# A change to a kernel

A Trainium2 kernel in raw Bass. Each change is traced through the code before it is run; then its result is given, and at the end why.

## The inputs

From the reference program:

~~~python
kernel_name = 'mk_prb_d1_jaxref_r4_eef77a'
_drawn_inputs = setup_inputs
def setup_inputs(seed: int=0):
    np.random.seed(seed)
    _w = jnp.asarray
    def _L0_attn_setup():
        import jax, jax.numpy as jnp
        import numpy as np
        B, T, D, H = (2, 512, 256, 16)
        DH = D // H
        ROPE_BASE = 10000.0
        def _rope(Xh, cos, sin):
            x0 = Xh[..., 0::2]
            x1 = Xh[..., 1::2]
            r0 = cos * x0 - sin * x1
            r1 = sin * x0 + cos * x1
            return jnp.stack((r0, r1), axis=-1).reshape(Xh.shape)
        key = jax.random.key(seed)
        ks = jax.random.split(key, 5)
        s = 1.0 / np.sqrt(D)
        return {'X': jax.random.normal(ks[0], (B, T, D), dtype=jnp.float32), 'W_q': jax.random.normal(ks[1], (D, D), dtype=jnp.float32) * s, 'W_k': jax.random.normal(ks[2], (D, D), dtype=jnp.float32) * s, 'W_v': jax.random.normal(ks[3], (D, D), dtype=jnp.float32) * s, 'W_o': jax.random.normal(ks[4], (D, D), dtype=jnp.float32) * s}
    _L0_attn_in = _L0_attn_setup()
    def _L0_ffn_setup():
        import jax, jax.numpy as jnp
        import numpy as np
        FP8_E4M3_MAX = 448.0
        def fake_quant_fp8(t):
            amax = jnp.max(jnp.abs(t))
            scale = FP8_E4M3_MAX / jnp.maximum(amax, 1e-12)
            q = (t * scale).astype(jnp.float8_e4m3fn).astype(jnp.float32)
            return q / scale
        key = jax.random.key(seed)
        k1, k2, k3 = jax.random.split(key, 3)
        d_in, d_out = (256, 256)
        x = jax.random.normal(k1, (4, 2048, d_in), dtype=jnp.float32)
        weight = jax.random.normal(k2, (d_out, d_in), dtype=jnp.float32) * (1.0 / np.sqrt(d_in))
        bias = jax.random.normal(k3, (d_out,), dtype=jnp.float32) * 0.01
        return {'x': x, 'weight': weight, 'bias': bias}
    _L0_ffn_in = _L0_ffn_setup()
    _d = {'L0_attn_X': _L0_attn_in['X'], 'L0_attn_W_q': _L0_attn_in['W_q'], 'L0_attn_W_k': _L0_attn_in['W_k'], 'L0_attn_W_v': _L0_attn_in['W_v'], 'L0_attn_W_o': _L0_attn_in['W_o'], 'L0_ffn_weight': _L0_ffn_in['weight'], 'L0_ffn_bias': _L0_ffn_in['bias']}
    _x0 = _d['L0_attn_X']
    _d['L0_attn_X'] = jax.random.normal(jax.random.fold_in(jax.random.key(seed), 1), (8, 512, 256), dtype=_x0.dtype)
    del _x0
    return _d
def setup_inputs(seed=0):
    import zlib
    import numpy as np
    out = dict(_drawn_inputs(seed))
    spreads = {}
    factors = {'L0_ffn_bias': 8.0}
    for name, (base, spread) in spreads.items():
        noise = np.random.default_rng([zlib.crc32(name.encode()), seed]).standard_normal(out[name].shape)
        drawn = base * np.exp(spread * noise) if base else spread * noise
        out[name] = jnp.asarray(drawn.astype(out[name].dtype))
    for name, factor in factors.items():
        out[name] = (out[name] * factor).astype(out[name].dtype)
    return out
~~~

## The kernel

This version passes the check below. Parts that the changes do not touch are left out, as marked.

~~~python
from contextlib import ExitStack
import numpy as np
import concourse.bass as bass
from concourse import mybir
F32 = mybir.dt.float32
BF16 = mybir.dt.bfloat16
U32 = mybir.dt.uint32
ALU = mybir.AluOpType
ACT = mybir.ActivationFunctionType
AX = mybir.AxisListType
P = 128
NB, T, D = 8, 512, 256
H, DH = 16, 16
J = DH // 2
NQ = T // P
NC = D // P
HG = 4
NG = H // HG
SLOTS = 5 * NG
PAIR = 2 * T
SCALE = float(DH) ** -0.5
EPS = 1e-5
# ... lines 23 to 26 left out
ROWS = 6 * DH
SHIFT = 2
# ... lines 29 to 33 left out
MISC = [(0, "mt", 1), (0, "qk", 0), (1, "v", 0), (2, "qk", 1), (4, "v", 1), (4, "o", 0),
        (5, "qk", 2), (6, "o", 1), (7, "qk", 3), (8, "o", 2), (8, "o", 3), (10, "at", 0), (11, "mt", 0),
        (12, "fin", 0), (13, "at", 1), (14, "fin", 1), (15, "at", 2), (16, "fin", 2), (17, "at", 3),
        (19, "fin", 3)]
SHARED_BANK = {(kind, k): i % 2 for i, (_, kind, k) in enumerate(MISC)}
HALVES = 2 * SLOTS
ST_BANK = [i % 3 for i in range(HALVES - 1)] + [1]
ST_BEFORE = [max(j for j in range(-HALVES, i) if ST_BANK[j % HALVES] == ST_BANK[i]) for i in range(HALVES)]
# ... lines 42 to 51 stand in the diff
    if u < 4:
        return [(2 * (u - 2) + half, 3, 0), (2 * (u - 2) + half, 1, P)]
    return [(2 * half + i, 2, 2 * P * i) for i in range(2)]
def attention_ffn_block(nc, x, wq, wk, wv, wo, wf, bias, cos, sin, out):
    with ExitStack() as ctx:
        def sb(name, shape, dt=F32):
            return ctx.enter_context(nc.sbuf_tensor(name, shape, dt))
        def pb(name, shape):
            return ctx.enter_context(nc.psum_tensor(name, shape, F32))
        def sem(name):
            return ctx.enter_context(nc.semaphore(name))
        wq_sb = sb("wq_sb", [P, NC, 2, P])
        wk_sb = sb("wk_sb", [P, NC, 2, P])
        wv_sb = sb("wv_sb", [P, NC, D])
        wo_sb = sb("wo_sb", [P, NC, D])
        wf_sb = sb("wf_sb", [P, NC, D])
        wf_q = sb("wf_q", [P, NC, D], BF16)
        bias_sb = sb("bias_sb", [P, D])
        cos_sb = sb("cos_sb", [P, T])
        sin_sb = sb("sin_sb", [P, T])
        ident = sb("ident", [P, P])
        ones2 = sb("ones2", [2, P])
        causal = sb("causal", [P, T])
        xnT = sb("xnT", [P, NC, NB * T])
        xn_v = sb("xn_v", [P, NC, T])
        q_st = sb("q_st", [P, 2, H, T], BF16)
        k_st = sb("k_st", [P, 2, H, T], BF16)
        v_sb = sb("v_sb", [P, NQ, H, 2 * DH])
        prob = [sb(f"prob{u}", [P, PAIR]) for u in range(5)]
        heads = sb("heads", [P, NG, T])
        prod = sb("prod", [P, 4, T])
        rot = sb("rot", [P, 2, T])
        rem = sb("rem", [P, 2, T])
        parts = sb("parts", [P, 2, 3, 2, T], BF16)
        scratch = sb("scratch", [P, 2, T], BF16)
        rowmax = sb("rowmax", [P, H * NQ])
        shift = sb("shift", [H * NQ // 2, SHIFT, P], BF16)
        rden = sb("rden", [P, H])
        attn = sb("attn", [P, NQ, D])
        attnT = sb("attnT", [P, 2, NC, P])
        x_res = sb("x_res", [P, NQ, D])
# ... lines 93 to 102 stand in the diff
        amax_d = sb("amax_d", [2, 2])
        amax_b = sb("amax_b", [P, 2])
        inv = sb("inv", [P, 2])
        scale = sb("scale", [P, 2])
        unscale = sb("unscale", [P, 2])
        both = sb("both", [P, 1])
        x_all = q_st[:, :, :, :].rearrange("p a h t -> p (a h t)").bitcast(F32).rearrange(
            "p (b n d) -> p b n d", b=NB, n=NQ)
        xn = [prob[i][:, :].rearrange("p (n d) -> p n d", n=NQ) for i in range(2)]
        qv = sb("qv", [P, NC * T])
        qe = sb("qe", [P, NC * T])
        st_ps = [pb(f"st_ps{i}", [P, T]) for i in range(3)]
        s_ps = [pb(f"s_ps{i}", [P, T]) for i in range(2)]
        o_ps = pb("o_ps", [P, T])
        m_ps = [pb(f"m_ps{i}", [P, T]) for i in range(2)]
        shared = {(kind, k): m_ps[bank] for (kind, k), bank in SHARED_BANK.items()}
# ... lines 119 to 124 stand in the diff
        res_in = sem("res_in")
        parts_out = sem("parts_out")
        stack_in = [sem(f"stack_in{g}") for g in range(NG)]
        shift_out = [sem(f"shift_out{i}") for i in range(2)]
        shift_in = [sem(f"shift_in{i}") for i in range(2)]
        y_out = sem("y_out")
# ... lines 131 to 137 stand in the diff
        xn_turned = sem("xn_turned")
        xnT_copied = sem("xnT_copied")
# ... lines 140 to 145 stand in the diff
        pv_done = sem("pv_done")
        exp_done = sem("exp_done")
        max_done = sem("max_done")
        roped = sem("roped")
# ... lines 150 to 160 left out
        agg_begun = sem("agg_begun")
        rotated = sem("rotated")
        hi_done = sem("hi_done")
        rem_done = sem("rem_done")
        mid_done = sem("mid_done")
        low_done = sem("low_done")
# ... lines 167 to 172 left out
        reader = {"qk": (roped, 4), "v": (v_copied, 2), "o": (normed, 4), "at": (at_copied, 4),
                  "fin": (fin_done, 4), "mt": (shift_done, 2)}
        ahead = {"qk": (2,) * 4, "v": (0,) * 2, "o": (-1,) * 4, "at": (-1,) * 4, "fin": (-1,) * 4, "mt": (1, 0)}
        def work(stages):
            stage_of = {2: 1, 1: 2, 0: 3, -1: 4}
            return [(s, kind, k) for s, kind, k in MISC if stage_of[ahead[kind][k]] in stages]
        block = ctx.enter_context(nc.Block())
# ... lines 180 to 186 stand in the diff
            with eng.Fori(0, (LOOP[1] - LOOP[0]) // 2) as i:
                iteration(2 * i + LOOP[0], 0, every, every)
                iteration(2 * i + LOOP[0] + 1, 1, every, every)
            iteration(6, 0, {2, 3, 4}, every)
            iteration(7, 1, {3, 4}, {2, 3, 4})
# ... lines 192 to 213 stand in the diff
                if 4 in stages:
                    wait_past(eng, y_out, 16 * (b - 1))
                    eng.dma_start(x_res[:, :, :], x[bass.ds(b - 1, 1)].rearrange("a (n p) d -> p (a n) d", p=P))\
                       .then_inc(res_in, 16)
                if 3 in stages and 2 in stages:
# ... lines 219 to 251 stand in the diff
                row = 0
                for run_ in runs:
                    rows = DH * len(run_)
                    eng.dma_start(dst[row:row + rows, par, h0:h0 + HG, :],
                                  src[DH * run_[0]:DH * run_[0] + rows, h0:h0 + HG, :]).then_inc(stack_in[g], 16)
                    row += rows
            def shift_rows(n, par, half_):
                eng.wait_ge(shift_done, 2 * n + half_ + 1)
                eng.dma_start(shift_dram[half_].rearrange("t a n -> a t n"), shift[:, :, :])\
                   .then_inc(shift_out[half_], 16)
                eng.wait_ge(shift_out[half_], 16 * (n + 1))
                h0 = half_ * (H // 2)
# ... lines 264 to 288 stand in the diff
                    u = s % 5
                    if u < 2:
                        ap, pat = prob[u].rearrange("p (h q) -> p h q", h=2)[:, :, 0:P], [[0, 2], [1, P]]
                    elif u < 4:
# ... lines 293 to 295 left out
                        ap, pat = prob[u].rearrange("p (h q) -> p h q", h=4)[:, :, 0:P], [[0, 4], [1, P]]
                    eng.wait_ge(exp_done, HALVES * b + 2 * (s + 1))
# ... lines 298 to 326 stand in the diff
                            eng.tensor_tensor(x_res[:, :, :], x_res[:, :, :],
                                              bias_sb[:, None, :].to_broadcast([P, NQ, D]), ALU.add)\
                               .then_inc(res_done, 1)
                        if s == 4:
                            eng.wait_ge(qc_done, b)
                            eng.tensor_tensor(qv[:, :], qv[:, :], qe[:, :], ALU.add).then_inc(qw_done, 1)
                        if s == 5:
                            eng.wait_ge(qw_done, b)
# ... lines 335 to 389 stand in the diff
            eng.wait_ge(wquant, 5)
            eng.tensor_scalar(scale[:, :], inv[:, :], FP8_MAX, None, ALU.mult).then_inc(wquant, 1)
# ... lines 392 to 413 stand in the diff
                    eng.wait_ge(s_full, BANKS * (b + 1) + f + 1)
                    if f == 0:
                        wait_past(eng, full["mt"], 2 * b + 1)
                    if f == BANKS // 2:
                        wait_past(eng, full["mt"], 2 * b + 2)
                    eng.sem_inc(max_begun)
                    for h, qb, col in MAX_BANKS[m]:
                        e = (2 * pair + h) * NQ + qb
                        w = P * (qb + 1)
# ... lines 423 to 438 stand in the diff
                    eng.wait_ge(full["o"], 4 * (b - 1) + qb + 1)
                    wait_past(eng, normed, 4 * (b - 1) + qb)
                    eng.reciprocal(rden[:, :, None], o[:, :, DH:DH + 1]).then_inc(recip_done, 1)
                    eng.wait_ge(recip_done, 4 * (b - 1) + qb + 1)
                    if qb == 0:
                        wait_past(eng, full["at"], 4 * (b - 1))
                    eng.tensor_tensor(attn[:, qb, :].rearrange("p (h w) -> p h w", h=H), o[:, :, 0:DH],
                                      rden[:, :, None].to_broadcast([P, H, DH]), ALU.mult).then_inc(normed, 1)
                def finish(qb):
                    bank = shared["fin", qb]
                    eng.wait_ge(full["fin"], 4 * (b - 1) + qb + 1)
# ... lines 450 to 454 left out
                def split_max(i):
                    bank = shared["mt", i]
# ... lines 457 to 459 left out
                    eng.wait_ge(full["mt"], c + 1)
                    wait_past(eng, shift_out[1 - i], 16 * (n + i))
                    eng.tensor_scalar(shift[:, 0, :], bank[0:rows, 0:P], -1.0, None, ALU.mult).then_inc(shift_hi, 1)
                    eng.wait_ge(shift_hi, c + 1)
                    eng.scalar_tensor_tensor(out=shift[:, 1, :], in0=bank[0:rows, 0:P], scalar=-1.0,
                                             in1=shift[:, 0, :], op0=ALU.mult, op1=ALU.subtract)\
                       .then_inc(shift_done, 1)
                for s in range(SLOTS):
                    if 2 in stages:
# ... lines 469 to 475 stand in the diff
                        eng.wait_ge(qv_done, b)
                        eng.tensor_scalar(qe[:, :].bitcast(U32), qv[:, :].bitcast(U32), 0x7F800000, None,
                                          ALU.bitwise_and).then_inc(qe_done, 1)
                    if s == 3 and 4 in stages:
                        eng.wait_ge(qe_done, b)
                        eng.tensor_scalar(qe[:, :], qe[:, :], 2.0 ** -6, 1.5 * 2.0 ** 20, ALU.max, ALU.mult)\
                           .then_inc(qc_done, 1)
# ... lines 483 to 505 stand in the diff
                        eng.wait_ge(pv_done, 12 * b + 3 * (g - 1) + (1, 1, 2, 2, 3)[u])
                    for half in range(2):
                        eng.wait_ge(st_full, 2 * (SLOTS * b + s) + half + 1)
                        eng.activation(prob[u][:, half * T:(half + 1) * T], st_ps[ST_BANK[2 * s + half]][:, :],
                                       ACT.Exp, scale=SCALE).then_inc(exp_done, 1)
                def copy_v(i):
                    bank = shared["v", i]
                    eng.wait_ge(full["v"], 2 * b + i + 1)
                    if i == 0:
                        wait_past(eng, pv_done, 12 * b)
                    eng.copy(v_sb[:, 2 * i:2 * i + 2, :, 0:DH],
                             bank[:, :].rearrange("p (k h w) -> p k h w", k=2, h=H)).then_inc(v_copied, 1)
                def copy_heads(bb, g):
                    eng.wait_ge(pv_done, 12 * bb + 3 * (g + 1))
                    if g == 0:
                        wait_past(eng, full["o"], 4 * bb)
                    eng.copy(heads[:, g, :], o_ps[:, :]).then_inc(heads_copied, 1)
                def copy_at(qb):
                    bank = shared["at", qb]
                    eng.wait_ge(full["at"], 4 * (b - 1) + qb + 1)
                    wait_past(eng, full["fin"], 4 * (b - 1) + max(qb - 1, 0))
                    eng.copy(attnT[:, qb % 2, :, :], bank[:, 0:D].rearrange("p (c n) -> p c n", c=NC))\
                       .then_inc(at_copied, 1)
                for s in range(SLOTS):
                    if 3 in stages:
                        exp(s)
                    if 4 in stages and s == 0:
                        wait_past(eng, xq_done, b - 1)
                        eng.mul(qv[:, :].rearrange("p (c t) -> p c t", c=NC),
                                xnT[:, :, bass.ds((b - 1) * T, T)], scale[:, 0:1]).then_inc(qv_done, 1)
                    if 4 in stages and s == 2:
                        copy_heads(b - 1, NG - 1)
                    for slot, kind, k in work(stages):
                        if slot == s and kind in ("v", "at"):
                            {"v": copy_v, "at": copy_at}[kind](k)
                    if 3 in stages and s in (7, 12, 17):
# ... lines 542 to 570 stand in the diff
                def scores(s):
                    g, u = divmod(s, 5)
                    if u == 0 and g % 2 == 0:
                        eng.wait_ge(shift_in[g // 2], 16 * (b + 1))
                    for half in range(2):
                        i = 2 * s + half
                        wait_past(eng, exp_done, HALVES * b + ST_BEFORE[i] + 1)
                        for j, kb, col in unit_parts(u, half):
                            h = g * HG + j
                            mm = eng.matmul(st_ps[ST_BANK[i]][:, col:col + T - kb * P],
                                            k_st[0:ROWS + SHIFT, par, h, kb * P:(kb + 1) * P],
                                            q_st[0:ROWS + SHIFT, par, h, kb * P:T], start=True, stop=True)
                        mm.then_inc(st_full, 1)
                        if half == 0 and 2 in stages:
                            scores_for_max(2 * s)
                def scores_for_max(f):
                    pair, m = divmod(f, len(MAX_BANKS))
                    if f % (BANKS // NG) == 0:
                        g = f // (BANKS // NG)
                        eng.wait_ge(stack_in[g], 16 * 6 * (n + 1))
                    wait_past(eng, max_done, ITEMS * n + (ITEMS_UP_TO[f - 2] if f >= 2 else ITEMS_UP_TO[f - 2] - ITEMS))
                    for i, qb, col in MAX_BANKS[m]:
                        h = 2 * pair + i
                        mm = eng.matmul(s_ps[f % 2][:, col:col + (qb + 1) * P],
# ... lines 595 to 607 stand in the diff
                        eng.wait_ge(xnv_in, 16 * (b + 1))
                    for t in range(2):
                        for c in range(NC):
                            mm = eng.matmul(bank[:, t * D:(t + 1) * D],
                                            xn_v[:, c, (2 * i + t) * P:(2 * i + t + 1) * P],
                                            wv_sb[:, c, :], start=(c == 0), stop=(c == NC - 1))
                    return mm
                def turn_heads(qb):
                    bank = shared["o", qb]
                    eng.wait_ge(heads_copied, 4 * b)
                    for g in range(NG):
                        mm = eng.transpose(bank[:, g * P:(g + 1) * P], heads[:, g, qb * P:(qb + 1) * P],
                                           ident[:, :])
                    return mm
                def turn_attn(qb):
                    bank = shared["at", qb]
                    eng.wait_ge(normed, 4 * (b - 1) + qb + 1)
                    for c in range(NC):
                        mm = eng.transpose(bank[:, c * P:(c + 1) * P], attn[:, qb, c * P:(c + 1) * P],
                                           ident[:, :])
                    return mm
                def outputs(qb):
                    bank = shared["fin", qb]
# ... lines 631 to 640 left out
                def turn_max(i):
                    bank = shared["mt", i]
                    eng.wait_ge(max_done, ITEMS * (b + ahead["mt"][i]) + ITEMS // 2 * (i + 1))
                    return eng.transpose(bank[0:H * NQ // 2, 0:P],
                                         rowmax[:, H * NQ // 2 * i:H * NQ // 2 * (i + 1)], ident[:, :])
                def pv(bb, g, step):
                    for kb in ((0,), (1, 3), (2,))[step]:
# ... lines 648 to 651 left out
                        eng.wait_ge(masked, SLOTS * bb + 5 * g + (2, 4, 5)[step])
                        for u in ((0, 1), (2, 3), (4,))[step]:
                            for i, k, col in [(i, k, T * half + col) for half in range(2)
                                              for i, k, col in unit_parts(u, half)]:
                                if k == kb:
                                    mm = eng.matmul(o_ps[32 * i:32 * i + 2 * DH, kb * P:T],
# ... lines 658 to 661 left out
                    mm.then_inc(pv_done, 1)
                todo = work(stages)
                done_before = work(before)
                def bank_free(at):
                    bank = SHARED_BANK[todo[at][1:]]
                    past = [(b, m) for m in todo[:at] if SHARED_BANK[m[1:]] == bank] or \
                           [(b - 1, m) for m in done_before if SHARED_BANK[m[1:]] == bank]
                    if past:
# ... lines 670 to 676 stand in the diff
                        scores(s)
                    elif 2 in stages:
                        scores_for_max(2 * s)
                    for at, item in enumerate(todo):
# ... lines 681 to 683 left out
                        do[item[1]](item[2]).then_inc(full[item[1]], 1)
# ... lines 685 to 693 left out
def kernel(L0_attn_X, L0_attn_W_q, L0_attn_W_k, L0_attn_W_v, L0_attn_W_o, L0_ffn_weight, L0_ffn_bias):
# ... lines 695 to 702 left out
    cos = np.ascontiguousarray(np.repeat(np.cos(angles), H, axis=0).astype(np.float32))
    sin = np.ascontiguousarray(np.repeat(np.sin(angles), H, axis=0).astype(np.float32))
# ... lines 705 to 713 left out
~~~

## The check

Each version is built for the chip and then run in the instruction-level simulator with its race detector on. The run must end, and the outputs must be finite and agree with the reference within bounds. A version can fail by a data race, a semaphore race, a deadlock, NaN or inf, wrong values, a read of memory that it has not written, or a refusal by the build. The simulator fills memory that was never written with NaN and refuses most reads of bytes that still belong to an earlier tile. The race detector takes semaphore waits and drains, with what follows from them, as order. Queue order serves between TensorE's matmuls and transposes, except in the row-tile case below; on another engine it does not order a compute instruction's write after an earlier compute instruction's read, whatever the distance. It also counts as data races, when nothing orders them, two engines on one PSUM bank and 32-partition quadrant, reads included; two matmuls from different row tiles of one tiling mode into one bank and quadrant; and two Pool instructions in which different Q7 cores both read or both write the same 16 partitions, the cores being counted from each operand's start partition. A wait on an engine's compute instruction covers its earlier compute instructions. Most reads of SBUF or PSUM bytes last written under another tensor's name are refused, padding included.

## Change 1, to the kernel above

~~~diff
--- before.py
+++ after.py
@@ -42,10 +42,13 @@
 def wait_past(eng, sem, count):
     if not (isinstance(count, int) and count <= 0):
         eng.wait_ge(sem, count)
-def over_pairs(eng, body):
-    body(0)
-    with eng.Fori(1, NB // 2) as i:
-        body(i)
+def each_batch(eng, step, between):
+    for n in range(4):
+        step(n, n % 2)
+        between(n)
+    with eng.Fori(2, NB // 2) as i:
+        for p in range(2):
+            step(2 * i + p, p)
 def unit_parts(u, half):
     if u < 2:
         return [(2 * u + half, 0, 0)]
@@ -93,10 +96,11 @@
         xq = sb("xq", [P, NC, T], BF16)
         stats = sb("stats", [P, 2, NQ, 6])
         mv_b = sb("mv_b", [P, 2, NQ, 2])
-        mv = sb("mv", [P, NB * NQ, 2])
-        ve = sb("ve", [P, NB * NQ])
-        half = sb("half", [P, NB * NQ])
-        rstd = sb("rstd", [P, NB * NQ])
+        ve = sb("ve", [P, 2, NQ])
+        nmean = sb("nmean", [P, 2, NQ])
+        half = sb("half", [P, NQ])
+        rstd = sb("rstd", [P, 2, NQ])
+        shift_x = sb("shift_x", [P, 2, NQ])
         amax = sb("amax", [P, NB + 1])
         amax2 = sb("amax2", [P, 2])
         amax_r = sb("amax_r", [2, 1])
@@ -119,6 +123,7 @@
         turn_ps = [[st_ps[0], st_ps[1]], [st_ps[2], o_ps]]
         qk_dram = nc.dram_tensor("qk_parts", [2, 2, 3, 2, J, H, T], BF16, kind="Internal").ap()
         shift_dram = nc.dram_tensor("shift_rows", [2, SHIFT, H * NQ // 2, P], BF16, kind="Internal").ap()
+        w_qk_in = sem("w_qk_in")
         w_in = sem("w_in")
         x_in = [sem(f"x_in{i}") for i in range(2)]
         xnv_in = sem("xnv_in")
@@ -131,7 +136,6 @@
         consts = sem("consts")
         ln_stat = sem("ln_stat")
         ln_agg = sem("ln_agg")
-        ln_mv = sem("ln_mv")
         ln_ve = sem("ln_ve")
         ln_rstd = sem("ln_rstd")
         xn_done = sem("xn_done")
@@ -140,6 +144,9 @@
         amax_done = sem("amax_done")
         amax_turned = sem("amax_turned")
         wquant = sem("wquant")
+        wf_scaled = sem("wf_scaled")
+        qw_exp = sem("qw_exp")
+        wo_scaled = sem("wo_scaled")
         st_full = sem("st_full")
         s_full = sem("s_full")
         full = {k: sem(f"{k}_full") for k in ("qk", "v", "o", "at", "fin", "mt")}
@@ -180,7 +187,6 @@
         LOOP = (2, 6)
         def run(eng, iteration):
             every = {1, 2, 3, 4}
-            iteration(-2, 0, {1}, set())
             iteration(-1, 1, {1, 2}, {1})
             iteration(0, 0, {1, 2, 3}, {1, 2})
             iteration(1, 1, every, {1, 2, 3})
@@ -192,22 +198,22 @@
             iteration(8, 0, {4}, {3, 4})
         @block.sync
         def _(eng):
-            for dst, src in ((wq_sb, wq), (wk_sb, wk)):
-                eng.dma_start(dst[:, :, :, :], src.rearrange("(c p) r m -> p c r m", p=P)).then_inc(w_in, 16)
-            for dst, src in ((wv_sb, wv), (wo_sb, wo), (wf_sb, wf)):
-                eng.dma_start(dst[:, :, :], src.rearrange("(c p) n -> p c n", p=P)).then_inc(w_in, 16)
-            eng.dma_start(cos_sb[:, :], cos).then_inc(w_in, 16)
-            eng.dma_start(sin_sb[:, :], sin).then_inc(w_in, 16)
-            eng.dma_start(bias_sb[:, :], bias.partition_broadcast(P)).then_inc(w_in, 16)
-            def load_x(i):
-                for p in range(2):
-                    wait_past(eng, x_in[p], 16 * i)
-                    eng.dma_start(x_all[:, bass.ds(2 * i + p, 1)].rearrange("p a n d -> p (a n) d"),
-                                  x[bass.ds(2 * i + p, 1)].rearrange("a (n p) d -> p (a n) d", p=P))\
-                       .then_inc(x_in[p], 16)
-            over_pairs(eng, load_x)
-            eng.wait_ge(xnT_copied, 2 * NB)
-            eng.dma_start(xn_v[:, :, :], xnT[:, :, 0:T]).then_inc(xnv_in, 16)
+            def load_x(n, p):
+                wait_past(eng, x_in[p], 8 * (n - p))
+                eng.dma_start(x_all[:, bass.ds(n, 1)].rearrange("p a n d -> p (a n) d"),
+                              x[bass.ds(n, 1)].rearrange("a (n p) d -> p (a n) d", p=P)).then_inc(x_in[p], 16)
+            def load_weights(n):
+                if n == 0:
+                    for dst, src in ((wq_sb, wq), (wk_sb, wk)):
+                        eng.dma_start(dst[:, :, :, :], src.rearrange("(c p) r m -> p c r m", p=P))\
+                           .then_inc(w_qk_in, 16)
+                    eng.dma_start(cos_sb[:, :], cos).then_inc(w_qk_in, 16)
+                    eng.dma_start(sin_sb[:, :], sin).then_inc(w_qk_in, 16)
+                elif n == 3:
+                    for dst, src in ((wf_sb, wf), (wv_sb, wv), (wo_sb, wo)):
+                        eng.dma_start(dst[:, :, :], src.rearrange("(c p) n -> p c n", p=P)).then_inc(w_in, 16)
+                    eng.dma_start(bias_sb[:, :], bias.partition_broadcast(P)).then_inc(w_in, 16)
+            each_batch(eng, load_x, load_weights)
             def iteration(b, par, stages, before):
                 if 3 in stages:
                     shift_rows(b, par, 1)
@@ -219,33 +225,38 @@
                     eng.wait_ge(full["v"], 2 * (b + 1))
                     eng.dma_start(xn_v[:, :, :], xnT[:, :, bass.ds((b + 1) * T, T)]).then_inc(xnv_in, 16)
                 if 1 in stages:
-                    n = b + 2
-                    eng.wait_ge(low_done, 2 * n + 1)
-                    eng.dma_start(qk_view(par, 0),
-                                  parts[:, 0].rearrange("p t r n -> p (t r) n")).then_inc(parts_out, 16)
-                    eng.wait_ge(parts_out, 32 * n + 16)
-                    for g in range(2):
-                        read_stack(b, par, g, "q", 3 in stages)
+                    query_stacks(b + 2, par, 3 in stages)
                 if 2 in stages:
                     shift_rows(b + 1, 1 - par, 0)
                 if 1 in stages:
-                    eng.wait_ge(low_done, 2 * n + 2)
-                    eng.dma_start(qk_view(par, 1),
-                                  parts[:, 1].rearrange("p t r n -> p (t r) n")).then_inc(parts_out, 16)
-                    eng.wait_ge(parts_out, 32 * n + 32)
-                    for g in range(NG):
-                        read_stack(b, par, g, "k", 3 in stages)
-                        if g >= 2:
-                            read_stack(b, par, g, "q", False)
+                    key_stacks(b + 2, par, 3 in stages)
                 if 4 in stages:
                     eng.wait_ge(fin_done, 4 * b)
                     eng.dma_start(out[bass.ds(b - 1, 1)].rearrange("a (n p) d -> p (a n) d", p=P),
                                   x_res[:, :, :]).then_inc(y_out, 16)
             def qk_view(par, which):
                 return qk_dram[par, which].rearrange("t r j h n -> (j h) (t r) n")
-            def read_stack(b, par, g, which, busy):
+            def query_stacks(n, par, busy):
+                eng.wait_ge(low_done, 2 * n + 1)
+                eng.dma_start(qk_view(par, 0),
+                              parts[:, 0].rearrange("p t r n -> p (t r) n")).then_inc(parts_out, 16)
+                eng.wait_ge(parts_out, 32 * n + 16)
+                if isinstance(n, int) and n < 2:
+                    eng.wait_ge(xn_done, NB // 2 * NQ * (n + 1))
+                for g in range(2):
+                    read_stack(n, par, g, "q", busy)
+            def key_stacks(n, par, busy):
+                eng.wait_ge(low_done, 2 * n + 2)
+                eng.dma_start(qk_view(par, 1),
+                              parts[:, 1].rearrange("p t r n -> p (t r) n")).then_inc(parts_out, 16)
+                eng.wait_ge(parts_out, 32 * n + 32)
+                for g in range(NG):
+                    read_stack(n, par, g, "k", busy)
+                    if g >= 2:
+                        read_stack(n, par, g, "q", False)
+            def read_stack(n, par, g, which, busy):
                 if busy:
-                    eng.wait_ge(st_full, HALVES * b + 10 * (g + 1))
+                    eng.wait_ge(st_full, HALVES * (n - 2) + 10 * (g + 1))
                 h0 = g * HG
                 dst, runs, w = (q_st, Q_PARTS, 0) if which == "q" else (k_st, K_PARTS, 1)
                 src = qk_dram[par, w].rearrange("t r j h n -> (t r j) h n")
@@ -264,25 +275,52 @@
                 eng.dma_start(q_st[ROWS:ROWS + SHIFT, par, h0:h0 + H // 2, :],
                               shift_dram[half_].rearrange("t a n -> t (a n)").rearrange(
                                   "t (h n) -> t h n", h=H // 2)).then_inc(shift_in[half_], 16)
+            query_stacks(0, 0, False)
+            key_stacks(0, 0, False)
+            eng.wait_ge(xnT_copied, 2 * NB)
+            eng.dma_start(xn_v[:, :, :], xnT[:, :, 0:T]).then_inc(xnv_in, 16)
             run(eng, iteration)
             eng.wait_ge(y_out, 16 * NB)
         @block.gpsimd
         def _(eng):
             eng.memset(ident[:, :], 0.0).then_inc(consts, 1)
+            eng.memset(half[:, :], -0.5).then_inc(consts, 1)
             eng.memset(causal[:, :], 0.0).then_inc(consts, 1)
             eng.memset(ones2[:, :], 1.0).then_inc(consts, 1)
-            eng.memset(half[:, :], -0.5).then_inc(consts, 1)
-            eng.memset(v_sb[:, :, :, :], 1.0).then_inc(consts, 1)
-            eng.wait_ge(consts, 5)
-            eng.memset(k_st[ROWS:ROWS + SHIFT, :, :, :].rearrange("p a h t -> p (a h t)").bitcast(F32),
-                       float(np.array([0x3F803F80], np.uint32).view(np.float32)[0])).then_inc(consts, 1)
-            eng.wait_ge(consts, 6)
+            eng.wait_ge(consts, 4)
             eng.affine_select(out=ident[:, :], in_=ident[:, :], compare_op=ALU.not_equal, fill=1.0,
                               base=0, pattern=[[-1, P]], channel_multiplier=1).then_inc(consts, 1)
             eng.affine_select(out=causal[:, T - P:T], in_=causal[:, T - P:T], compare_op=ALU.is_ge, fill=NEG,
                               base=0, pattern=[[-1, P]], channel_multiplier=1).then_inc(consts, 1)
-            eng.wait_ge(ln_ve, 1)
-            eng.tensor_tensor(rstd[:, :], ve[:, :], half[:, :], ALU.pow).then_inc(ln_rstd, 1)
+            def invert(n, p):
+                eng.wait_ge(ln_ve, 2 * n + 2)
+                wait_past(eng, xn_done, NQ * (n - 1))
+                eng.tensor_tensor(rstd[:, p, :], ve[:, p, :], half[:, :], ALU.pow).then_inc(ln_rstd, 1)
+                eng.wait_ge(ln_rstd, 2 * n + 1)
+                eng.tensor_tensor(shift_x[:, p, :], nmean[:, p, :], rstd[:, p, :], ALU.mult).then_inc(ln_rstd, 1)
+            def rotate(n, w):
+                eng.wait_ge(roped, 4 * n + 2 * w + 2)
+                wait_past(eng, rem_done, 2 * n + w)
+                eng.tensor_tensor(rot[:, 0, :], prod[:, 0, :], prod[:, 2, :], ALU.subtract).then_inc(rotated, 1)
+                eng.tensor_tensor(rot[:, 1, :], prod[:, 1, :], prod[:, 3, :], ALU.add).then_inc(rotated, 1)
+            def remainder(n, w):
+                eng.wait_ge(rotated, 4 * n + 2 * w + 2)
+                eng.wait_ge(hi_done, 2 * n + w + 1)
+                wait_past(eng, low_done, 2 * n + w)
+                eng.tensor_tensor(rem[:, :, :], rot[:, :, :], parts[:, w, 0], ALU.subtract).then_inc(rem_done, 1)
+            def low(n, w):
+                eng.wait_ge(mid_done, 2 * n + w + 1)
+                eng.tensor_tensor(parts[:, w, 2], rem[:, :, :], parts[:, w, 1], ALU.subtract).then_inc(low_done, 1)
+            def parts_of_first(n):
+                if n == 2:
+                    rotate(0, 0)
+                if n == 3:
+                    remainder(0, 0)
+                    rotate(0, 1)
+                    low(0, 0)
+                    remainder(0, 1)
+                    low(0, 1)
+            each_batch(eng, invert, parts_of_first)
             def iteration(b, par, stages, before):
                 n = b + 2
                 def mask(s):
@@ -298,29 +336,16 @@
                     eng.sem_inc(mask_begun)
                     eng.affine_select(out=ap, in_=ap, compare_op=ALU.is_ge, fill=0.0, base=0,
                                       pattern=pat, channel_multiplier=-1).then_inc(masked, 1)
-                def rotate(w):
-                    eng.wait_ge(roped, 4 * n + 2 * w + 2)
-                    wait_past(eng, rem_done, 2 * n + w)
-                    eng.tensor_tensor(rot[:, 0, :], prod[:, 0, :], prod[:, 2, :], ALU.subtract).then_inc(rotated, 1)
-                    eng.tensor_tensor(rot[:, 1, :], prod[:, 1, :], prod[:, 3, :], ALU.add).then_inc(rotated, 1)
-                def remainder(w):
-                    eng.wait_ge(rotated, 4 * n + 2 * w + 2)
-                    eng.wait_ge(hi_done, 2 * n + w + 1)
-                    wait_past(eng, low_done, 2 * n + w)
-                    eng.tensor_tensor(rem[:, :, :], rot[:, :, :], parts[:, w, 0], ALU.subtract).then_inc(rem_done, 1)
-                def low(w):
-                    eng.wait_ge(mid_done, 2 * n + w + 1)
-                    eng.tensor_tensor(parts[:, w, 2], rem[:, :, :], parts[:, w, 1], ALU.subtract).then_inc(low_done, 1)
                 for s in range(SLOTS):
                     if 3 in stages:
                         mask(s)
                     if 1 in stages:
                         if s in (3, 8):
-                            rotate(s // 8)
+                            rotate(n, s // 8)
                         if s in (6, 11):
-                            remainder(s // 11)
+                            remainder(n, s // 11)
                         if s in (9, 14):
-                            low(s // 14)
+                            low(n, s // 14)
                     if 4 in stages:
                         if s == 7:
                             eng.wait_ge(res_in, 16 * b)
@@ -335,55 +360,71 @@
                             wait_past(eng, full["fin"], 4 * (b - 1))
                             eng.tensor_tensor(xq.rearrange("p c t -> p (c t)"), qv[:, :], qe[:, :],
                                               ALU.subtract).then_inc(xq_done, 1)
-            eng.wait_ge(w_in, 16 * 8)
+            nw = NC * D
+            eng.wait_ge(wquant, 8)
+            eng.tensor_tensor(qv[:, 0:nw], qv[:, 0:nw], qe[:, 0:nw], ALU.add).then_inc(wquant, 1)
+            eng.wait_ge(wquant, 9)
+            eng.tensor_tensor(wf_q[:, :, :].rearrange("p c n -> p (c n)"), qv[:, 0:nw], qe[:, 0:nw],
+                              ALU.subtract).then_inc(wquant, 1)
+            eng.memset(v_sb[:, :, :, :], 1.0).then_inc(consts, 1)
+            eng.wait_ge(consts, 7)
+            eng.memset(k_st[ROWS:ROWS + SHIFT, :, :, :].rearrange("p a h t -> p (a h t)").bitcast(F32),
+                       float(np.array([0x3F803F80], np.uint32).view(np.float32)[0])).then_inc(consts, 1)
+            eng.wait_ge(w_in, 16 * 4)
             run(eng, iteration)
         @block.vector
         def _(eng):
-            with eng.Fori(0, NB // 2) as i:
-                for p in range(2):
-                    eng.wait_ge(x_in[p], 16 * (i + 1))
-                    for t in range(NQ):
-                        eng.bn_stats(stats[:, p, t, :],
-                                     x_all[:, bass.ds(2 * i + p, 1), t, :].rearrange("p a d -> p (a d)"))\
-                           .then_inc(ln_stat, 1)
-                    eng.wait_ge(ln_stat, 8 * i + 4 * (p + 1))
-                    eng.sem_inc(agg_begun)
-                    for t in range(NQ):
-                        eng.bn_aggr(mv_b[:, p, t, :], stats[:, p, t, :]).then_inc(ln_agg, 1)
-                    eng.wait_ge(ln_agg, 8 * i + 4 * (p + 1))
-                    eng.tensor_copy(mv[:, bass.ds((2 * i + p) * NQ, NQ), :], mv_b[:, p, :, :]).then_inc(ln_mv, 1)
-            eng.wait_ge(ln_mv, NB)
-            eng.tensor_scalar(ve[:, :], mv[:, :, 1], EPS, None, ALU.add).then_inc(ln_ve, 1)
-            eng.wait_ge(ln_rstd, 1)
-            def normalise(i):
-                for p in range(2):
-                    if p == 0:
-                        wait_past(eng, xn_turned, 4 * i - 2)
-                    else:
-                        wait_past(eng, xn_turned, 4 * i)
-                    for t in range(NQ):
-                        row = (2 * i + p) * NQ + t
-                        eng.tensor_scalar(xn[p][:, t, :],
-                                          x_all[:, bass.ds(2 * i + p, 1), t, :].rearrange("p a d -> p (a d)"),
-                                          mv[:, bass.ds(row, 1), 0], rstd[:, bass.ds(row, 1)],
-                                          ALU.subtract, ALU.mult).then_inc(xn_done, 1)
-                    eng.wait_ge(xn_done, 8 * i + 4 * (p + 1))
-                    eng.tensor_reduce(amax[:, bass.ds(2 * i + p, 1)], xn[p], AX.XY, ALU.max,
-                                      apply_absolute_value=True).then_inc(amax_done, 1)
-            over_pairs(eng, normalise)
-            eng.wait_ge(w_in, 16 * 8)
+            def statistics(n, p):
+                eng.wait_ge(x_in[p], 8 * (n - p) + 16)
+                for t in range(NQ):
+                    eng.bn_stats(stats[:, p, t, :], x_all[:, bass.ds(n, 1), t, :].rearrange("p a d -> p (a d)"))\
+                       .then_inc(ln_stat, 1)
+                eng.wait_ge(ln_stat, NQ * (n + 1))
+                eng.sem_inc(agg_begun)
+                for t in range(NQ):
+                    eng.bn_aggr(mv_b[:, p, t, :], stats[:, p, t, :]).then_inc(ln_agg, 1)
+                eng.wait_ge(ln_agg, NQ * (n + 1))
+                wait_past(eng, ln_rstd, 2 * (n - 1))
+                eng.tensor_scalar(ve[:, p, :], mv_b[:, p, :, 1], EPS, None, ALU.add).then_inc(ln_ve, 1)
+                eng.tensor_scalar(nmean[:, p, :], mv_b[:, p, :, 0], -1.0, None, ALU.mult).then_inc(ln_ve, 1)
+                if not (isinstance(n, int) and n == 0):
+                    largest(n - 1, 1 - p)
+            def largest(n, p):
+                eng.wait_ge(xn_done, NQ * (n + 1))
+                eng.tensor_reduce(amax[:, bass.ds(n, 1)], xn[p], AX.XY, ALU.max,
+                                  apply_absolute_value=True).then_inc(amax_done, 1)
+            def rope(n, k):
+                bank = shared["qk", k]
+                r = k % 2
+                eng.wait_ge(full["qk"], 4 * n + k + 1)
+                if r == 0:
+                    wait_past(eng, rotated, 4 * n + k)
+                a, c = (prod[:, 0, :], prod[:, 1, :]) if r == 0 else (prod[:, 3, :], prod[:, 2, :])
+                eng.tensor_tensor(a, bank[:, :], cos_sb[:, :], ALU.mult)
+                eng.tensor_tensor(c, bank[:, :], sin_sb[:, :], ALU.mult).then_inc(roped, 1)
+            def rope_first(n):
+                if n == 2:
+                    eng.wait_ge(w_qk_in, 16 * 4)
+                    rope(0, 0)
+                    rope(0, 1)
+                if n == 3:
+                    rope(0, 2)
+                    rope(0, 3)
+            each_batch(eng, statistics, rope_first)
+            largest(NB - 1, 1)
+            eng.wait_ge(w_in, 16 * 4)
             eng.tensor_reduce(amax[:, NB:NB + 1], wf_sb[:, :, :], AX.XY, ALU.max,
                               apply_absolute_value=True).then_inc(amax_done, 1)
             eng.wait_ge(amax_done, NB + 1)
             eng.tensor_reduce(amax2[:, 0:1], amax[:, 0:NB], AX.X, ALU.max).then_inc(amax_done, 1)
             eng.tensor_copy(amax2[:, 1:2], amax[:, NB:NB + 1]).then_inc(amax_done, 1)
             eng.wait_ge(amax_turned, 1)
-            eng.tensor_reduce(amax_r[:, :], m_ps[0][0:2, 0:P], AX.X, ALU.max).then_inc(wquant, 1)
-            eng.wait_ge(consts, 8)
+            eng.tensor_reduce(amax_r[:, :], s_ps[0][0:2, 0:P], AX.X, ALU.max).then_inc(wquant, 1)
+            eng.wait_ge(consts, 6)
             eng.wait_ge(wquant, 1)
             eng.tensor_scalar(amax_d[:, :], ident[0:2, 0:2], amax_r[:, 0:1], None, ALU.mult).then_inc(wquant, 1)
             eng.wait_ge(amax_turned, 2)
-            eng.tensor_scalar(amax_b[:, :], m_ps[0][:, 0:2], 1e-12, None, ALU.max).then_inc(wquant, 1)
+            eng.tensor_scalar(amax_b[:, :], s_ps[0][:, 0:2], 1e-12, None, ALU.max).then_inc(wquant, 1)
             eng.wait_ge(wquant, 3)
             eng.reciprocal(inv[:, :], amax_b[:, :]).then_inc(wquant, 1)
             eng.tensor_scalar(unscale[:, :], amax_b[:, :], 1.0 / FP8_MAX, None, ALU.mult).then_inc(wquant, 1)
@@ -392,22 +433,12 @@
             eng.tensor_tensor(both[:, :], unscale[:, 0:1], unscale[:, 1:2], ALU.mult).then_inc(wquant, 1)
             eng.wait_ge(wquant, 7)
             nw = NC * D
-            wf_f = wf_sb[:, :, :].rearrange("p c n -> p (c n)")
-            eng.tensor_scalar(qv[:, 0:nw], wf_f, scale[:, 1:2], None, ALU.mult).then_inc(wquant, 1)
-            eng.wait_ge(wquant, 8)
+            eng.wait_ge(wf_scaled, 1)
             eng.tensor_scalar(qe[:, 0:nw].bitcast(U32), qv[:, 0:nw].bitcast(U32), 0x7F800000, None,
-                              ALU.bitwise_and).then_inc(wquant, 1)
-            eng.wait_ge(wquant, 9)
+                              ALU.bitwise_and).then_inc(qw_exp, 1)
+            eng.wait_ge(qw_exp, 1)
             eng.tensor_scalar(qe[:, 0:nw], qe[:, 0:nw], 2.0 ** -6, 1.5 * 2.0 ** 20, ALU.max, ALU.mult)\
                .then_inc(wquant, 1)
-            eng.wait_ge(wquant, 10)
-            eng.tensor_tensor(qv[:, 0:nw], qv[:, 0:nw], qe[:, 0:nw], ALU.add).then_inc(wquant, 1)
-            eng.wait_ge(wquant, 11)
-            eng.tensor_tensor(wf_q[:, :, :].rearrange("p c n -> p (c n)"), qv[:, 0:nw], qe[:, 0:nw],
-                              ALU.subtract).then_inc(wquant, 1)
-            eng.tensor_scalar(wo_sb[:, :, :], wo_sb[:, :, :], scale[:, 0:1], scale[:, 1:2], ALU.mult, ALU.mult)\
-               .then_inc(wquant, 1)
-            eng.wait_ge(wquant, 13)
             def iteration(b, par, stages, before):
                 def row_max(f):
                     pair, m = divmod(f, len(MAX_BANKS))
@@ -423,16 +454,6 @@
                         eng.tensor_tensor_reduce(scratch[:, f % 2, col:col + w], s_ps[f % 2][:, col:col + w],
                                                  causal[:, T - w:T], 1.0, NEG, ALU.add, ALU.max,
                                                  rowmax[:, e:e + 1]).then_inc(max_done, 1)
-                def rope(k):
-                    bank = shared["qk", k]
-                    n = b + 2
-                    r = k % 2
-                    eng.wait_ge(full["qk"], 4 * n + k + 1)
-                    if r == 0:
-                        wait_past(eng, rotated, 4 * n + k)
-                    a, c = (prod[:, 0, :], prod[:, 1, :]) if r == 0 else (prod[:, 3, :], prod[:, 2, :])
-                    eng.tensor_tensor(a, bank[:, :], cos_sb[:, :], ALU.mult)
-                    eng.tensor_tensor(c, bank[:, :], sin_sb[:, :], ALU.mult).then_inc(roped, 1)
                 def norm(qb):
                     bank = shared["o", qb]
                     o = bank[:, :].rearrange("p (h w) -> p h w", h=H)
@@ -469,7 +490,7 @@
                         row_max(2 * s)
                     for slot, kind, k in work(stages):
                         if slot == s and kind in ("qk", "o", "fin", "mt"):
-                            {"qk": rope, "o": norm, "fin": finish, "mt": split_max}[kind](k)
+                            {"qk": lambda i: rope(b + 2, i), "o": norm, "fin": finish, "mt": split_max}[kind](k)
                     if 2 in stages:
                         row_max(2 * s + 1)
                     if s == 1 and 4 in stages:
@@ -483,23 +504,48 @@
             run(eng, iteration)
         @block.scalar
         def _(eng):
-            with eng.Fori(0, NB // 2) as i:
-                for p in range(2):
-                    for c in range(NC):
-                        eng.wait_ge(xn_turned, 4 * i + 2 * p + c + 1)
-                        eng.copy(xnT[:, c, bass.ds((2 * i + p) * T, T)], turn_ps[p][c][:, :])\
-                           .then_inc(xnT_copied, 1)
-            eng.wait_ge(consts, 8)
-            eng.wait_ge(wquant, 13)
+            def normalise(n, p):
+                eng.wait_ge(ln_rstd, 2 * n + 2)
+                wait_past(eng, amax_done, n - 1)
+                wait_past(eng, xn_turned, 2 * n - 2)
+                for t in range(NQ):
+                    eng.activation(xn[p][:, t, :], x_all[:, bass.ds(n, 1), t, :].rearrange("p a d -> p (a d)"),
+                                   ACT.Identity, bias=shift_x[:, p, t:t + 1], scale=rstd[:, p, t:t + 1])\
+                       .then_inc(xn_done, 1)
+                if not (isinstance(n, int) and n == 0):
+                    copy_turned(n - 1, 1 - p)
+            def copy_turned(n, p):
+                for c in range(NC):
+                    eng.wait_ge(xn_turned, 2 * n + c + 1)
+                    eng.copy(xnT[:, c, bass.ds(n * T, T)], turn_ps[p][c][:, :]).then_inc(xnT_copied, 1)
+            def high(n, w):
+                eng.wait_ge(rotated, 4 * n + 2 * w + 2)
+                wait_past(eng, parts_out, 32 * n)
+                eng.copy(parts[:, w, 0], rot[:, :, :]).then_inc(hi_done, 1)
+            def middle(n, w):
+                eng.wait_ge(rem_done, 2 * n + w + 1)
+                eng.copy(parts[:, w, 1], rem[:, :, :]).then_inc(mid_done, 1)
+            def parts_of_first(n):
+                if n == 3:
+                    for w in range(2):
+                        high(0, w)
+                        middle(0, w)
+            each_batch(eng, normalise, parts_of_first)
+            copy_turned(NB - 1, 1)
+            nw = NC * D
+            eng.wait_ge(wquant, 7)
+            eng.mul(qv[:, 0:nw], wf_sb[:, :, :].rearrange("p c n -> p (c n)"), scale[:, 1:2]).then_inc(wf_scaled, 1)
+            eng.wait_ge(w_in, 16 * 4)
+            eng.mul(wo_sb[:, :, :], wo_sb[:, :, :], scale[:, 0:1]).then_inc(wo_scaled, 1)
+            eng.wait_ge(wo_scaled, 1)
+            eng.mul(wo_sb[:, :, :], wo_sb[:, :, :], scale[:, 1:2]).then_inc(wo_scaled, 1)
             def iteration(b, par, stages, before):
                 n = b + 2
-                def high(w):
-                    eng.wait_ge(rotated, 4 * n + 2 * w + 2)
-                    wait_past(eng, parts_out, 32 * n)
-                    eng.copy(parts[:, w, 0], rot[:, :, :]).then_inc(hi_done, 1)
-                def middle(w):
-                    eng.wait_ge(rem_done, 2 * n + w + 1)
-                    eng.copy(parts[:, w, 1], rem[:, :, :]).then_inc(mid_done, 1)
+                if 3 in stages and 3 not in before:
+                    eng.wait_ge(consts, 7)
+                    eng.wait_ge(amax_done, NB)
+                if 4 in stages and 4 not in before:
+                    eng.wait_ge(wquant, 10)
                 def exp(s):
                     g, u = divmod(s, 5)
                     if g > 0 or not isinstance(b, int) or b > 0:
@@ -542,29 +588,44 @@
                         copy_heads(b, s // 5 - 1)
                     if 1 in stages:
                         if s in (5, 10):
-                            high(s // 10)
+                            high(n, s // 10)
                         if s in (8, 13):
-                            middle(s // 13)
+                            middle(n, s // 13)
             run(eng, iteration)
         @block.tensor
         def _(eng):
-            eng.wait_ge(consts, 8)
-            def turn_rows(i):
-                for p in range(2):
-                    eng.wait_ge(xn_done, 8 * i + 4 * (p + 1))
-                    wait_past(eng, xnT_copied, 4 * i)
-                    for c in range(NC):
-                        for t in range(NQ):
-                            mm = eng.transpose(turn_ps[p][c][:, t * P:(t + 1) * P],
-                                               xn[p][:, t, c * P:(c + 1) * P], ident[:, :])
-                        mm.then_inc(xn_turned, 1)
-            over_pairs(eng, turn_rows)
+            eng.wait_ge(consts, 6)
+            def turn_rows(n, p):
+                eng.wait_ge(xn_done, NQ * (n + 1))
+                wait_past(eng, xnT_copied, 2 * (n - 1))
+                for c in range(NC):
+                    for t in range(NQ):
+                        mm = eng.transpose(turn_ps[p][c][:, t * P:(t + 1) * P],
+                                           xn[p][:, t, c * P:(c + 1) * P], ident[:, :])
+                    mm.then_inc(xn_turned, 1)
+            def project(n, k):
+                w = (wq_sb, wk_sb)[k // 2]
+                for c in range(NC):
+                    mm = eng.matmul(shared["qk", k][:, :], w[:, c, k % 2, :], xnT[:, c, bass.ds(n * T, T)],
+                                    start=(c == 0), stop=(c == NC - 1))
+                return mm
+            def project_first(n):
+                if n in (1, 2):
+                    for k in (2 * n - 2, 2 * n - 1):
+                        if k == 0:
+                            eng.wait_ge(w_qk_in, 16 * 4)
+                            eng.wait_ge(xnT_copied, 2)
+                        else:
+                            earlier = [j for j in range(k) if SHARED_BANK["qk", j] == SHARED_BANK["qk", k]]
+                            if earlier:
+                                eng.wait_ge(roped, earlier[-1] + 1)
+                        project(0, k).then_inc(full["qk"], 1)
+            each_batch(eng, turn_rows, project_first)
             eng.wait_ge(amax_done, NB + 3)
-            eng.transpose(m_ps[0][0:2, 0:P], amax2[:, :], ident[:, :]).then_inc(amax_turned, 1)
+            eng.transpose(s_ps[0][0:2, 0:P], amax2[:, :], ident[:, :]).then_inc(amax_turned, 1)
             eng.wait_ge(wquant, 2)
-            eng.matmul(m_ps[0][:, 0:2], ones2[:, :], amax_d[:, :], start=True, stop=True).then_inc(amax_turned, 1)
-            eng.wait_ge(w_in, 16 * 8)
-            eng.wait_ge(wquant, 13)
+            eng.matmul(s_ps[0][:, 0:2], ones2[:, :], amax_d[:, :], start=True, stop=True).then_inc(amax_turned, 1)
+            eng.wait_ge(wquant, 3)
             eng.wait_ge(xnT_copied, 2 * NB)
             def iteration(b, par, stages, before):
                 n = b + 1
@@ -595,13 +656,6 @@
                                         q_st[0:ROWS, 1 - par, h, qb * P:(qb + 1) * P],
                                         k_st[0:ROWS, 1 - par, h, 0:(qb + 1) * P], start=True, stop=True)
                     mm.then_inc(s_full, 1)
-                def project(k):
-                    bank = shared["qk", k]
-                    w = (wq_sb, wk_sb)[k // 2]
-                    for c in range(NC):
-                        mm = eng.matmul(bank[:, :], w[:, c, k % 2, :], xnT[:, c, bass.ds((b + 2) * T, T)],
-                                        start=(c == 0), stop=(c == NC - 1))
-                    return mm
                 def project_v(i):
                     bank = shared["v", i]
                     if i == 0:
@@ -670,7 +724,13 @@
                         b_, (_, kind, k) = past[-1]
                         done, per = reader[kind]
                         eng.wait_ge(done, per * (b_ + ahead[kind][k]) + k + 1)
-                do = {"qk": project, "v": project_v, "o": turn_heads, "at": turn_attn, "fin": outputs,
+                if 3 in stages and 3 not in before:
+                    eng.wait_ge(consts, 8)
+                    eng.wait_ge(w_in, 16 * 4)
+                if 4 in stages and 4 not in before:
+                    eng.wait_ge(wquant, 10)
+                    eng.wait_ge(wo_scaled, 2)
+                do = {"qk": lambda k: project(b + 2, k), "v": project_v, "o": turn_heads, "at": turn_attn, "fin": outputs,
                       "mt": turn_max}
                 for s in range(SLOTS):
                     if 3 in stages:
~~~

### Trace

1. Hunks in order.
- `each_batch` replaces `over_pairs`: n=0..3 unrolled with `between(n)`, n=4..7 in a loop.
- `ve`, `nmean`, `rstd`, `shift_x` become [P,2,NQ]; `mv` goes; new semaphores `w_qk_in`, `wf_scaled`, `qw_exp`, `wo_scaled`.
- `iteration(-2, …)` is removed.
- Sync: loads split over `w_qk_in` and `w_in`; `query_stacks(0,0)` and `key_stacks(0,0)` precede `run`.
- Pool: `invert`, batch-0 rotate/remainder/low, end of weight quantisation, late memsets of `v_sb` and `k_st`.
- Vector: `statistics`, `largest`, early `rope`; amax bank moves to `s_ps[0]`.
- Scalar: `normalise`, `copy_turned`, `wf_sb`/`wo_sb` scaling.
- Tensor: `turn_rows`, `project_first`, later waits on `consts`, `wquant`, `wo_scaled`.

2. `x_in`. Load n waits for `8 * (n - p)`: n=2 gives 16, n=7 gives 48. `statistics` waits for 8(n−p)+16: 16 at n=0, 64 at n=7. One DMA is in flight per semaphore, but the issuer does not wait for Vector to pass its wait. Each x_in value still has one possible meeting increment, as loads on one semaphore are serialised. `w_qk_in` and `w_in` each get four DMAs and are waited on only at 64.

3. Alias of `x_all` and `q_st`. A partition holds 2·16·512 bf16 = 8192 fp32; a batch is 1024 fp32. Parity 0 covers batches 0–3, group g being batch g; parity 1 covers batches 4–7. Do stack writes overtake x reads? `query_stacks(0,0)` waits `xn_done >= NB // 2 * NQ * (n + 1)` = 16, so batches 0–3 are normalised. Their `bn_stats` reads precede through ln_stat, ln_ve, ln_rstd. `key_stacks(0,0)` is issued after that same wait. In iteration(-1), n=1 waits for 32, and `xnT_copied >= 16` came before. The shift rows land later still.

4. Layer-norm chain. `invert` waits `ln_ve >= 2n+2` and `xn_done >= NQ*(n-1)`, which covers Scalar's reads of slot p for batch n−2. `statistics` rewrites `ve[:, p]` after `ln_rstd >= 2(n-1)`, both Pool reads of batch n−2. `half` is the second memset, under `consts >= 4`. Is the rewrite of `stats[:, p]` ordered after `bn_aggr` of n−2? The wait on ln_agg in step n−2 does it. `mv_b[:, p]` was read by the two `tensor_scalar` of n−2; the `ln_stat` wait in step n is on later Vector instructions and covers them. `normalise` waits `amax_done >= n-1` (largest(n−2)) and `xn_turned >= 2n-2`. The value is x·rstd − mean·rstd in fp32, with per-partition SBUF scale and bias, which the Trainium skill (ScalarE: Activation LUTs) lists as legal.

5. Deadlock in the prologue? Orders:
- Vector: stat0, stat1+largest0, stat2+largest1, rope0, rope1, stat3+largest2, rope2, rope3, stat4…
- Tensor: turn0, turn1, proj0, proj1, turn2, proj2, proj3, turn3…
- Pool: inv0–2, rotate(0,0), inv3, remainder(0,0), rotate(0,1), low(0,0), remainder(0,1), low(0,1), inv4…
- Scalar: norm0, norm1+copy0, norm2+copy1, norm3+copy2, high0, mid0, high1, mid1, norm4+copy3…

MISC indices of qk are 1, 3, 6, 8, so banks are 1, 1, 0, 0. proj1 waits `roped >= 1`, and rope0 follows largest1 (needs norm1) and stat2. norm2 needs inv2 and xn_turned 2, both free. copy1 needs turn1, ahead of proj0. proj0 needs copy0. turn2 follows proj1 and needs norm2. rope2 waits `rotated >= 2` and proj2; proj3 waits `roped >= 3`. high0, remainder(0,0), mid0, rotate(0,1) (roped 4, rem_done 1), low(0,0), high1, remainder(0,1), mid1, low(0,1) chain forward. turn3 needs norm3 and copy1. No cycle forms.

6. Batch-0 buffers. rope2 rewrites `prod[0]`, `prod[1]` after rotated 2, which covers both reads; rope3 comes after that wait. rotate(0,1) rewrites `rot` after rem_done 1, and remainder waited on hi_done 1. remainder(0,1) rewrites `rem` after low_done 1, itself after mid_done 1.

7. `m_ps` reuse in iteration(-1), `before={1}`. Work is qk0–3 and mt0 (index 11, bank 1). For qk0, `past` falls to `done_before`, last bank-1 item qk1 at b_=−2: roped ≥ 4·0+1+1 = 2. For qk2: roped ≥ 4. These match the prologue counts.

8. `s_ps[0]` for amax. The transpose, Vector reduce, matmul (after wquant 2) and second read are chained. `eng.wait_ge(wquant, 3)` orders the first `scores_for_max` write after the `amax_b` read. Can count 3 come from elsewhere? Scalar no longer increments; Pool increments only after 8.

9. `wquant` counts. Vector gives 1–7, then 8 for the `qe` max/mult; Pool gives 9, 10. Scalar's `qv` write waits 7. The Pool add reads `qv`, ordered through wf_scaled, qw_exp, wquant 8. Stage 4 rewrites `qv` after `wquant >= 10`; Vector's `qe` rewrite follows `qv_done`. `wo_sb` is scaled twice with `wo_scaled` between, and Tensor waits for 2. Pool's wait on 8 needs only prologue work.

10. `consts`. Four memsets, two selects (5, 6), `v_sb` 7, `k_st` 8. The `v_sb` increment follows waits on wquant that descend from `consts >= 6` waits. `causal` is covered by Vector's `consts >= 6`. `copy_v` follows `consts >= 7`, and `scores` follows 8. The first `exp` writes `prob[0]` (alias `xn`) after `amax_done >= NB`; transposes reading it precede st_full.

11. The `k_st` memset, rows 96–97, all heads, both parities. Formerly it finished before any stack DMA. It now overlaps `key_stacks(0,0)` and `scores_for_max`. ROWS = 96; the stack DMAs fill `row:row + rows`, and `scores_for_max` reads `0:ROWS`. The definitions of K_PARTS and Q_PARTS are left out; six parts of 16 rows give 0–95, disjoint from 96–97.

12. Pool-core rule on that memset. It starts at partition 96 with 2 partitions, so counting from the start partition, core 0 writes the 16-partition block 96–111. The check flags two Pool instructions where different cores both write the same 16 partitions. The earlier full-height writes use core 6 for 96–111; `eng.wait_ge(consts, 7)` covers the `v_sb` memset, the `wf_q` write and everything before. What follows? `eng.wait_ge(w_in, 64)`, then iteration(-1): the first Pool instruction is rotate(1,0) at s=3, writing `rot` on all 128 partitions, core 6 for 96–111. Its waits are `roped >= 6` and `rem_done >= 2`. rem_done 2 comes from a Pool instruction before the memset. roped 6 descends from Tensor in iteration(-1), where `consts >= 8` is not yet awaited: that wait is under `3 in stages`, first true at b=0. Vector waits only for 6. In the passing version `eng.wait_ge(consts, 6)` directly followed this memset, before further Pool writes; the change drops that closing wait and keeps the opening one. The Trainium skill (GPSIMD Engine Reference) states that consecutive Pool instructions are no barrier between Q7 cores. The memset and rotate(1,0) thus have no order. They write different tensors, but the passing code also fenced the memset on both sides against writes to other tensors, and the check's wording names partitions, not bytes.

13. Weighing. Counts, aliases and banks close, and no deadlock appears. The one open item is step 12, unordered on every schedule: core 0 in the `k_st` memset against core 6 in `rot[:, 0, :]`. If the detector demands overlapping bytes the version passes, with the `q_st` alias closed by the `xn_done` wait. The forecast is a data race.

Verdict before the run: it fails with a data race (chance of passing: 30 in 100).

### Result

The version failed with a data race.

~~~text
RaceCondition: Serialization hazard (Pool instruction with Q7 core 0 writing SBUF partitions 96-111 then Pool instruction with Q7 core 6 writing SBUF partitions 96-111): the earlier instruction is Pool instruction #39 and engine Pool is only synchronized with Pool instructions through #38 when the current instruction issues; two Q7 cores both reading, or both writing, the same 16 SBUF partitions at the same time can corrupt data and hang the Pool engine (seen on trn2 hardware). Make the Pool engine wait for the earlier instruction's completion before it issues the current one.
Earlier instruction:
I-594 :  PL Memset wait:S[consts]>=7 out=[dt.float32@k_st_set+786432:[[8192, 2], [1, 8192]]] mode=Const constant=1065369472  update:S[consts]++1
Current instruction:
I-598 :  PL TensorTensor wait:S[rem_done]>=2 out=[dt.float32@rot_set:[[1024, 128], [1, 512]]] in=[dt.float32@prod_set:[[2048, 128], [1, 512]], dt.float32@prod_set+1024:[[2048, 128], [1, 512]]] op=AluOpType.subtract  update:S[rotated]++1
~~~

## Trying a fix

Step 12 already names this fault: Pool #39 is the `k_st` memset (`consts` >= 7, core 0 on 96-111), and the current instruction is `rotate(1, 0)`, writing `rot` by core 6. Pool is synchronized only through #38. A closing `eng.wait_ge(consts, 8)` on Pool supplies the missing order.

~~~diff
--- before.py
+++ after.py
@@ -371,4 +371,5 @@
             eng.memset(k_st[ROWS:ROWS + SHIFT, :, :, :].rearrange("p a h t -> p (a h t)").bitcast(F32),
                        float(np.array([0x3F803F80], np.uint32).view(np.float32)[0])).then_inc(consts, 1)
+            eng.wait_ge(consts, 8)
             eng.wait_ge(w_in, 16 * 4)
             run(eng, iteration)
~~~

Four memsets, two selects, `v_sb` and `k_st` give exactly 8, so the wait returns only once the memset is complete, and every later Pool instruction comes after it. The memset needs only count 7, so no cycle arises, and no increment is added. The other printed Pool operands start at partition 0. What remains is a fault later in the run, in the new prologue or in left-out lines, hidden by this early stop. Chance of passing: 83 in 100.

The patched version passed the check.

The run confirms the cause and the patch. One completion wait on Pool cures the fault and keeps the rest of change 1. It gives up only the overlap of the `k_st` memset with Pool's later instructions. No second fault appeared. The run does not show how a chip behaves, since the patched version was not run on one.

## Why change 1 failed

The rule comes from the message and the check: two Pool instructions in which different Q7 cores both read, or both write, the same 16 partitions need a wait or an explicit drain between them, even when the tensors differ. Before the change, `eng.wait_ge(consts, 6)` directly followed this memset and supplied that wait.

The message says the chip can be harmed: corrupt data and a hung Pool engine, seen on trn2. A chip run: not run.

The trace in hindsight. Step 7 is false in one detail: `(11, "mt", 0)` is slot 11 but index 12 of MISC, so mt0 is in bank 0, not bank 1; the counts for qk0 and qk2 stand, because mt0 comes after them in `todo`. Step 8's "Scalar no longer increments" is misleading, since Scalar raised no `wquant` in the original kernel either; its conclusion stands. Step 12 decided the case and holds. The doubt in step 13, whether the detector needs overlapping bytes, is settled: `k_st` and `rot` are different tensors and the pair was reported. Step 11 rested on the left-out `K_PARTS` and `Q_PARTS`, step 7 partly on left-out lines around `bank_free`, and step 2 accepted that the issuer does not wait for Vector, on the ground that the loads on one `x_in` semaphore are serialised. The patched version keeps all these lines unchanged, so the check accepts them.

To carry over. When a Pool instruction is moved, count the Q7 cores from the start partition of each operand, in it and in the Pool instructions on both sides of its new place. Where different cores of two instructions both read, or both write, the same 16 partitions, a wait that follows from the completion of the earlier one, or an explicit drain of Pool, must stand between them, even when the tensors differ.
